# A change to a kernel

A Trainium2 kernel in raw Bass. Each change is traced through the code before it is run; then its result is given, and at the end why.

## The inputs

From the reference program:

~~~python
kernel_name = 'mk_dlrm_tower_d1_rec_r8_a581c6'
~~~

The reference program's inputs, by name, type and shape:

~~~text
r_dense_features: float32 [2048, 128]
ids: int32 [2048, 26]
tbl_0: float32 [1250, 128]
tbl_1: float32 [125000, 128]
tbl_2: float32 [12500, 128]
tbl_3: float32 [1250, 128]
tbl_4: float32 [1000, 128]
tbl_5: float32 [1250, 128]
tbl_6: float32 [1250, 128]
tbl_7: float32 [12500, 128]
tbl_8: float32 [1250, 128]
tbl_9: float32 [1000, 128]
tbl_10: float32 [1250, 128]
tbl_11: float32 [1000, 128]
tbl_12: float32 [1000, 128]
tbl_13: float32 [12500, 128]
tbl_14: float32 [1000, 128]
tbl_15: float32 [1250, 128]
tbl_16: float32 [1250, 128]
tbl_17: float32 [12500, 128]
tbl_18: float32 [12500, 128]
tbl_19: float32 [1250, 128]
tbl_20: float32 [1000, 128]
tbl_21: float32 [1000, 128]
tbl_22: float32 [1250, 128]
tbl_23: float32 [12500, 128]
tbl_24: float32 [12500, 128]
tbl_25: float32 [1000, 128]
W_top1: float32 [607, 512]
b_top1: float32 [512]
W_top2: float32 [512, 256]
b_top2: float32 [256]
W_top3: float32 [256, 1]
~~~

## The kernel

This version passes the check below.

~~~python
from contextlib import ExitStack
import concourse.bass as bass
from concourse import mybir
BATCH, DIM = 2048, 128
ROWS = (1250, 125000, 12500, 1250, 1000, 1250, 1250, 12500, 1250, 1000, 1250, 1000, 1000, 12500, 1000, 1250,
        1250, 12500, 12500, 1250, 1000, 1000, 1250, 12500, 12500, 1000)
FIELDS = len(ROWS)
SHORT, LONG = 1000, 1250
LONGS = [f for f in range(FIELDS) if ROWS[f] == LONG][:2]
ONE_HOT = [f for f in range(FIELDS) if ROWS[f] == SHORT] + LONGS
GATHERED = [f for f in range(FIELDS) if f not in ONE_HOT]
PART_ROWS = 125
EVEN_ROWS = PART_ROWS // 16 * 16
VECTORS = FIELDS + 1
DENSE = VECTORS - 1
PAIRS = VECTORS * (VECTORS - 1) // 2
DELTAS = VECTORS // 2
TILE = 128
TILES = 2
CHUNK = TILES * TILE
CHUNKS = BATCH // CHUNK
ALL_TILES = CHUNKS * TILES
BANK = 512
QUADS = 4
COUPLE = 2
PRODUCT = COUPLE * VECTORS
HALF_ARRAY = 64
PRODUCT_ROWS = HALF_ARRAY + PRODUCT
CHUNK_GROUPS = CHUNK // QUADS
STEP_GROUPS = 8
TILE_STEPS = TILE // QUADS // STEP_GROUPS
CHUNK_STEPS = TILES * TILE_STEPS
BATCH_VECTORS = BANK // TILE
TILE_ROWS = len(GATHERED)
TILE_BATCHES = -(-TILE_ROWS // BATCH_VECTORS)
CHUNK_BATCHES = TILES * TILE_BATCHES
RING = 32
TILE_SLOTS = 3
PAIR = BANK // CHUNK
HOT = len(ONE_HOT)
HOT_PAIRS = HOT // PAIR
PARTS = [ROWS[ONE_HOT[PAIR * j]] // PART_ROWS for j in range(HOT_PAIRS)]
FIRST_PART = [PAIR * sum(PARTS[:j]) for j in range(HOT_PAIRS + 1)]
FIRST_MASK = [sum(PARTS[:j]) for j in range(HOT_PAIRS + 1)]
MASKS = FIRST_MASK[-1]
MASK_RING = 8
ID_RING = 5
BANKS = 4
KINDS = [ROWS[SHORT_] // PART_ROWS for SHORT_ in (ONE_HOT[0], ONE_HOT[-1])]
HIDDEN1, HIDDEN2 = 512, 256
PAIR_TILES = 3
PAIR_ROWS = PAIRS // PAIR_TILES
KTILES = PAIR_TILES + 1
MTILES1, MTILES2 = HIDDEN1 // 128, HIDDEN2 // 128
WRAP = VECTORS + DELTAS - 1
SLOT = QUADS * CHUNK_GROUPS
SLOTS = VECTORS * WRAP + (VECTORS + 1) * (VECTORS - 1) + 1
FIRST_SLOT = VECTORS * (WRAP - DELTAS)
SCRATCH_DMAS = 2 * QUADS
def tile_batch(b):
    return range(b * BATCH_VECTORS, min((b + 1) * BATCH_VECTORS, TILE_ROWS))
def batch_of_row(g):
    return g // TILE_ROWS * TILE_BATCHES + g % TILE_ROWS // BATCH_VECTORS
def part_of(h, k):
    j, m = divmod(h, PAIR)
    return FIRST_PART[j] + m * PARTS[j] + k
def build(nc, dense, ids, ids_of_field, tables, w1, b1, w2, b2, w3, out):
    fp32, fp32r, int32 = mybir.dt.float32, mybir.dt.float32r, mybir.dt.int32
    ALU, ACT = mybir.AluOpType, mybir.ActivationFunctionType
    scratch = [nc.dram_tensor(f"scratch{n}", (SLOTS, QUADS, CHUNK_GROUPS), fp32, kind="Internal").ap()
               for n in range(2)]
    with ExitStack() as ctx:
        def sb(name, shape, dt=fp32):
            return ctx.enter_context(nc.sbuf_tensor(name, shape, dt))
        def ps(name, shape):
            return ctx.enter_context(nc.psum_tensor(name, shape, fp32))
        def sem(name):
            return ctx.enter_context(nc.semaphore(name))
        identity = sb("identity", [128, 128])
        row_of_int = sb("row_of_int", [128, sum(KINDS)], int32)
        ids_sb = sb("ids_sb", [TILE, ALL_TILES, FIELDS], int32)
        hot_ids = sb("hot_ids", [128, ID_RING, PAIR * CHUNK], int32)
        masks = sb("masks", [PART_ROWS, MASK_RING, PAIR * CHUNK], fp32r)
        high = sb("high", [PART_ROWS, FIRST_PART[-1], DIM], fp32r)
        low = sb("low", [PART_ROWS, FIRST_PART[-1], DIM], fp32r)
        rows = sb("rows", [TILE, RING, DIM])
        vectors = sb("vectors", [DIM, TILE_SLOTS * TILE, VECTORS])
        products = sb("products", [128, PRODUCT, CHUNK_GROUPS])
        dense_sb = sb("dense_sb", [DIM, 2, CHUNK])
        features = sb("features", [128, KTILES, CHUNK])
        w1_sb = sb("w1_sb", [128, KTILES, HIDDEN1])
        w2_sb = sb("w2_sb", [128, MTILES1, HIDDEN2])
        w3_sb = sb("w3_sb", [128, MTILES2])
        b1_sb = sb("b1_sb", [128, MTILES1])
        b2_sb = sb("b2_sb", [128, MTILES2])
        hidden1 = sb("hidden1", [128, MTILES1, CHUNK])
        hidden2 = sb("hidden2", [128, MTILES2, CHUNK])
        y_sb = hidden2[0:1, 1, :]
        w1_again = hidden2[:, :, :].rearrange("p m n -> p (m n)")
        spare = ((vectors[:, 2 * TILE:3 * TILE, :].rearrange("p s v -> p (s v)"), (0, 1, 8)),
                 (products[:, :, :].rearrange("p x g -> p (x g)"), (2, 3, 9)),
                 (w1_sb[:, :, :].rearrange("p k n -> p (k n)"), (4, 5)),
                 (features[:, :, :].rearrange("p k n -> p (k n)"), (6,)),
                 (hidden1[:, :, :].rearrange("p k n -> p (k n)"), (7,)))
        def stage(h):
            for place, hs in spare:
                if h in hs:
                    at = sum(PARTS[before // PAIR] for before in hs[:hs.index(h)]) * DIM
                    return place[:, at:at + PARTS[h // PAIR] * DIM].rearrange("p (k d) -> p k d", d=DIM)
        moved = ps("moved", [128, BANK])
        banks = ps("banks", [128, BANKS, BANK])
        mlp = ps("mlp", [128, 2, BANK])
        row_of = ps("row_of", [128, BANK])
        ids_loaded = [sem(f"ids_loaded{n}") for n in range(2)]
        hot_ids_loaded = [sem(f"hot_ids_loaded{n}") for n in range(ID_RING)]
        dense_loaded = [sem(f"dense_loaded{n}") for n in range(2)]
        table_loaded = [sem(f"table_loaded{n}") for n in range(HOT)]
        weights_loaded = sem("weights_loaded")
        constants_made = sem("constants_made")
        rows_loaded = [sem(f"rows_loaded{b}") for b in range(CHUNK_BATCHES)]
        rows_numbered = sem("rows_numbered")
        high_made = sem("high_made")
        low_made = sem("low_made")
        weights_summed = sem("weights_summed")
        mask_made = sem("mask_made")
        mask_used = sem("mask_used")
        pair_kept = sem("pair_kept")
        dense_placed = sem("dense_placed")
        dense_kept = sem("dense_kept")
        batch_ready = sem("batch_ready")
        batch_kept = sem("batch_kept")
        step_ready = sem("step_ready")
        step_kept = sem("step_kept")
        scratch_written = sem("scratch_written")
        pairs_loaded = sem("pairs_loaded")
        first_ready = sem("first_ready")
        first_kept = sem("first_kept")
        second_ready = sem("second_ready")
        second_kept = sem("second_kept")
        y_ready = sem("y_ready")
        y_kept = sem("y_kept")
        out_written = sem("out_written")
        WEIGHTS = 7
        CONSTANTS = 4
        def of_tile(t):
            return t % TILE_SLOTS * TILE
        def of_chunk(c, v, count):
            first, second = of_tile(TILES * c), of_tile(TILES * c + 1)
            whole = vectors[:, first:first + 1, v:v + 1]
            return bass.AP(whole.tensor, whole.offset,
                           [list(whole.ap[0]), [1, count], [(second - first) * VECTORS, TILES], [VECTORS, TILE]])
        block = ctx.enter_context(nc.Block())
        @block.sync
        def _(sp):
            def load_ids(n, tiles):
                sp.dma_start(ids_sb[:, tiles, :],
                             ids[tiles.start * TILE:tiles.stop * TILE, :].rearrange("(t p) f -> p t f", p=TILE))\
                    .then_inc(ids_loaded[n], 16)
            def load_table(h):
                table, parts = tables[ONE_HOT[h]], PARTS[h // PAIR]
                for p in (slice(0, EVEN_ROWS), slice(EVEN_ROWS, PART_ROWS)):
                    sp.dma_start(stage(h)[p, :, :],
                                 table[p.start * parts:p.stop * parts, :].rearrange("(p k) d -> p k d", k=parts))\
                        .then_inc(table_loaded[h], 16)
            def load_hot_ids(c, j):
                n = c * HOT_PAIRS + j
                if c >= CHUNKS:
                    return
                if n >= ID_RING:
                    c_, j_ = divmod(n - ID_RING, HOT_PAIRS)
                    sp.wait_ge(mask_made, c_ * MASKS + FIRST_MASK[j_ + 1])
                sp.dma_start(hot_ids[:, n % ID_RING, :],
                             ids_of_field[c:c + 1, j * PAIR * CHUNK:(j + 1) * PAIR * CHUNK]
                             .broadcast_to([128, PAIR * CHUNK])).then_inc(hot_ids_loaded[n % ID_RING], 16)
            def load_dense(c):
                if c >= CHUNKS:
                    return
                if c >= 2:
                    sp.wait_ge(dense_kept, c - 1)
                sp.dma_start(dense_sb[:, c % 2, :], dense[c * DIM:(c + 1) * DIM, :]).then_inc(dense_loaded[c % 2], 16)
            def write_products(c):
                sp.wait_ge(step_kept, (c + 1) * CHUNK_STEPS)
                if c >= 2:
                    sp.wait_ge(pairs_loaded, 16 * (c - 1))
                for q in range(QUADS):
                    couple, s = divmod(q, COUPLE)
                    block_row, block_column = HALF_ARRAY * couple + VECTORS * s, VECTORS * (COUPLE - 1 - s)
                    for rows_, columns, slot in (
                        ((0, VECTORS - 1), (0, VECTORS - 1), VECTORS * (WRAP - VECTORS + 1)),
                        ((DELTAS + 1, VECTORS), (VECTORS - DELTAS, VECTORS), (VECTORS + 1) * (DELTAS + 1)),
                    ):
                        height, width = rows_[1] - rows_[0], columns[1] - columns[0]
                        into = bass.AP(scratch[c % 2].tensor, slot * SLOT + q * CHUNK_GROUPS,
                                       [[(VECTORS + 1) * SLOT, height], [VECTORS * SLOT, width], [1, CHUNK_GROUPS]])
                        sp.dma_start(into, products[block_row + rows_[0]:block_row + rows_[1],
                                                    block_column + columns[0]:block_column + columns[1], :])\
                            .then_inc(scratch_written, 16)
            def load_pairs(c):
                sp.wait_ge(scratch_written, 16 * SCRATCH_DMAS * (c + 1))
                if c:
                    sp.wait_ge(first_ready, MTILES1 * c)
                sp.dma_start(features[0:PAIR_ROWS, 0:PAIR_TILES, :],
                             scratch[c % 2][FIRST_SLOT:FIRST_SLOT + PAIRS, :, :]
                             .rearrange("(k p) q g -> p k (q g)", p=PAIR_ROWS)).then_inc(pairs_loaded, 16)
            def store_y(c):
                if c < 0:
                    return
                sp.wait_ge(y_kept, c + 1)
                sp.dma_start(out[c * CHUNK:(c + 1) * CHUNK, :].rearrange("b o -> o b"), y_sb).then_inc(out_written, 16)
            load_ids(0, slice(0, TILES))
            load_hot_ids(0, 0)
            load_table(0)
            load_table(1)
            load_ids(1, slice(TILES, ALL_TILES))
            load_hot_ids(0, 1)
            load_table(2)
            load_table(3)
            load_hot_ids(0, 2)
            load_table(4)
            load_table(5)
            load_dense(0)
            load_table(6)
            load_table(7)
            load_hot_ids(0, 3)
            load_table(8)
            load_table(9)
            load_hot_ids(0, 4)
            sp.wait_ge(low_made, HOT)
            for into, source in (
                (w1_sb[0:PAIR_ROWS, 0:PAIR_TILES, :], w1[0:PAIRS, :].rearrange("(k p) n -> p k n", p=PAIR_ROWS)),
                (w1_sb[:, PAIR_TILES, :], w1[PAIRS:PAIRS + DIM, :]),
                (w1_again, w1[PAIRS + DIM:PAIRS + 2 * DIM, :]),
                (w2_sb[:, :, :], w2.rearrange("(k p) n -> p k n", p=128)),
                (w3_sb[:, :], w3),
                (b1_sb[:, :], b1),
                (b2_sb[:, :], b2),
            ):
                sp.dma_start(into, source).then_inc(weights_loaded, 16)
            load_dense(1)
            for j in range(HOT_PAIRS):
                load_hot_ids(1, j)
            def chunk(i):
                write_products(i - 1)
                load_pairs(i - 1)
                load_hot_ids(i + 1, 0)
                load_hot_ids(i + 1, 1)
                load_dense(i + 1)
                store_y(i - 2)
                load_hot_ids(i + 1, 2)
                load_hot_ids(i + 1, 3)
                load_hot_ids(i + 1, 4)
            for i in range(1, CHUNKS):
                chunk(i)
            write_products(CHUNKS - 1)
            load_pairs(CHUNKS - 1)
            store_y(CHUNKS - 2)
            store_y(CHUNKS - 1)
            sp.wait_ge(out_written, 16 * CHUNKS)
        @block.gpsimd
        def _(pool):
            nc.gpsimd.memset(identity[:, :], 0.0).then_inc(constants_made, 1)
            for n, parts in enumerate(KINDS):
                first = sum(KINDS[:n])
                nc.gpsimd.iota(row_of_int[:, first:first + parts], pattern=[[1, parts]], base=0,
                               channel_multiplier=parts)\
                    .then_inc(constants_made, 1)
            pool.wait_ge(constants_made, CONSTANTS - 1)
            nc.gpsimd.affine_select(out=identity[:, :], in_=identity[:, :], compare_op=ALU.not_equal, fill=1.0,
                                    base=0, pattern=[[-1, 128]], channel_multiplier=1).then_inc(constants_made, 1)
            def gather(tile, b):
                last = tile * TILE_ROWS + tile_batch(b)[-1]
                if last >= RING:
                    pool.wait_ge(batch_ready, batch_of_row(last - RING) + 1)
                for v in tile_batch(b):
                    f = GATHERED[v]
                    pool.indirect_dma_start(
                        rows[:, (tile * TILE_ROWS + v) % RING, :], None, tables[f][:, :],
                        bass.IndirectOffsetOnAxis(ap=ids_sb[:, tile, f:f + 1], axis=0),
                    ).then_inc(rows_loaded[tile % TILES * TILE_BATCHES + b], 16)
            for tile in range(ALL_TILES):
                if tile == 0:
                    pool.wait_ge(ids_loaded[0], 16)
                if tile == TILES:
                    pool.wait_ge(ids_loaded[1], 16)
                for b in range(TILE_BATCHES):
                    gather(tile, b)
        @block.tensor
        def _(pe):
            def turn(t, b):
                if t >= ALL_TILES:
                    return
                n = t * TILE_BATCHES + b
                batch = tile_batch(b)
                pe.wait_ge(rows_loaded[t % TILES * TILE_BATCHES + b], (t // TILES + 1) * 16 * len(batch))
                if n:
                    pe.wait_ge(batch_kept, n)
                for m, v in enumerate(batch):
                    last = nc.tensor.transpose(moved[:, m * TILE:(m + 1) * TILE],
                                               rows[:, (t * TILE_ROWS + v) % RING, :], identity[:, :])
                last.then_inc(batch_ready, 1)
            def look_up(c, j):
                if c == 0:
                    pe.wait_ge(low_made, PAIR * (j + 1))
                elif j < BANKS:
                    pe.wait_ge(step_kept, (c - 1) * CHUNK_STEPS + max(range(j, CHUNK_STEPS, BANKS)) + 1)
                if j >= BANKS:
                    pe.wait_ge(pair_kept, c * HOT_PAIRS + j - BANKS + 1)
                for k in range(PARTS[j]):
                    mask = c * MASKS + FIRST_MASK[j] + k
                    pe.wait_ge(mask_made, mask + 1)
                    for m in range(PAIR):
                        for part in (high, low):
                            last = nc.tensor.matmul(banks[:, j % BANKS, m * CHUNK:(m + 1) * CHUNK], part[:, part_of(j * PAIR + m, k), :],
                                                    masks[:, mask % MASK_RING, m * CHUNK:(m + 1) * CHUNK],
                                                    start=(part is high and m == 0 and k == 0),
                                                    stop=(part is low and m == PAIR - 1 and k == PARTS[j] - 1))
                    last.then_inc(mask_used, 1)
            def multiply(c, s):
                n = c * CHUNK_STEPS + s
                if s == 0:
                    pe.wait_ge(batch_kept, c * CHUNK_BATCHES + TILE_BATCHES)
                    pe.wait_ge(pair_kept, (c + 1) * HOT_PAIRS)
                    pe.wait_ge(dense_placed, c + 1)
                if s == TILE_STEPS:
                    pe.wait_ge(batch_kept, (c + 1) * CHUNK_BATCHES)
                if s >= BANKS:
                    pe.wait_ge(step_kept, n + 1 - BANKS)
                t, of_step = divmod(s, TILE_STEPS)
                for g in range(STEP_GROUPS):
                    at = of_tile(c * TILES + t) + (of_step * STEP_GROUPS + g) * QUADS
                    for couple in range(QUADS // COUPLE):
                        two = vectors[:, at + couple * COUPLE:at + (couple + 1) * COUPLE, :]\
                            .rearrange("d s v -> d (s v)")
                        to = couple * HALF_ARRAY
                        last = nc.tensor.matmul(banks[to:to + PRODUCT, s % BANKS, g * PRODUCT:(g + 1) * PRODUCT],
                                                two, two, start=True, stop=True, tile_position=(0, to))
                last.then_inc(step_ready, 1)
            def first_layer(c, m):
                if c < 0:
                    return
                if m == 0:
                    pe.wait_ge(pairs_loaded, 16 * (c + 1))
                    pe.wait_ge(dense_kept, c + 1)
                    if c == 0:
                        pe.wait_ge(weights_summed, 1)
                    else:
                        pe.wait_ge(second_kept, MTILES2 * c)
                        pe.wait_ge(y_kept, c)
                if m >= 2:
                    pe.wait_ge(first_kept, MTILES1 * c + m - 1)
                for k in range(KTILES):
                    height = PAIR_ROWS if k < PAIR_TILES else DIM
                    last = nc.tensor.matmul(mlp[:, m % 2, 0:CHUNK], w1_sb[0:height, k, m * 128:(m + 1) * 128],
                                            features[0:height, k, :], start=(k == 0), stop=(k == KTILES - 1))
                last.then_inc(first_ready, 1)
            def second_layer(c, m):
                if c < 0:
                    return
                if m == 0:
                    pe.wait_ge(first_kept, MTILES1 * (c + 1))
                for k in range(MTILES1):
                    last = nc.tensor.matmul(mlp[:, m, 0:CHUNK], w2_sb[:, k, m * 128:(m + 1) * 128], hidden1[:, k, :],
                                            start=(k == 0), stop=(k == MTILES1 - 1))
                last.then_inc(second_ready, 1)
            def last_layer(c):
                if c < 0:
                    return
                pe.wait_ge(second_kept, MTILES2 * (c + 1))
                for m in range(MTILES2):
                    last = nc.tensor.matmul(mlp[0:1, 0, 0:CHUNK], w3_sb[:, m:m + 1], hidden2[:, m, :],
                                            start=(m == 0), stop=(m == MTILES2 - 1))
                last.then_inc(y_ready, 1)
            def first_chunk():
                look_up(0, 0)
                turn(0, 0)
                look_up(0, 1)
                turn(0, 1)
                look_up(0, 2)
                turn(0, 2)
                look_up(0, 3)
                turn(0, 3)
                turn(1, 0)
                look_up(0, 4)
                turn(1, 1)
                multiply(0, 0)
                multiply(0, 1)
                turn(1, 2)
                multiply(0, 2)
                multiply(0, 3)
                turn(1, 3)
                multiply(0, 4)
                multiply(0, 5)
                turn(2, 0)
                multiply(0, 6)
                multiply(0, 7)
                turn(2, 1)
            def chunk(i):
                a_now, b_now, a_next = TILES * i, TILES * i + 1, TILES * (i + 1)
                c = i - 1 if i < CHUNKS - 1 else -1
                look_up(i, 0)
                turn(a_now, 2)
                last_layer(i - 2)
                look_up(i, 1)
                turn(a_now, 3)
                look_up(i, 2)
                turn(b_now, 0)
                look_up(i, 3)
                turn(b_now, 1)
                look_up(i, 4)
                first_layer(c, 0)
                multiply(i, 0)
                first_layer(c, 1)
                turn(b_now, 2)
                multiply(i, 1)
                multiply(i, 2)
                first_layer(c, 2)
                turn(b_now, 3)
                multiply(i, 3)
                first_layer(c, 3)
                multiply(i, 4)
                turn(a_next, 0)
                multiply(i, 5)
                second_layer(c, 0)
                multiply(i, 6)
                turn(a_next, 1)
                second_layer(c, 1)
                multiply(i, 7)
            pe.wait_ge(constants_made, CONSTANTS)
            first_chunk()
            for i in range(1, CHUNKS):
                chunk(i)
            for c in (CHUNKS - 2, CHUNKS - 1):
                for m in range(MTILES1):
                    first_layer(c, m)
                for m in range(MTILES2):
                    second_layer(c, m)
                last_layer(c)
        @block.vector
        def _(dve):
            def split(h):
                dve.wait_ge(high_made, h + 1)
                p = slice(part_of(h, 0), part_of(h, PARTS[h // PAIR]))
                nc.vector.tensor_tensor(low[:, p, :], stage(h)[0:PART_ROWS, :, :], high[:, p, :].bitcast(fp32),
                                        ALU.subtract).then_inc(low_made, 1)
            def make_masks(c, j):
                n = c * HOT_PAIRS + j
                dve.wait_ge(hot_ids_loaded[n % ID_RING], 16 * (n // ID_RING + 1))
                for k in range(PARTS[j]):
                    mask = c * MASKS + FIRST_MASK[j] + k
                    if mask >= MASK_RING:
                        dve.wait_ge(mask_used, mask + 1 - MASK_RING)
                    row = sum(KINDS[:KINDS.index(PARTS[j])]) + k
                    nc.vector.tensor_tensor(masks[:, mask % MASK_RING, :], hot_ids[0:PART_ROWS, n % ID_RING, :],
                                            row_of[0:PART_ROWS, row:row + 1].broadcast_to([PART_ROWS, PAIR * CHUNK]),
                                            ALU.is_equal).then_inc(mask_made, 1)
            def place_dense(c):
                if c >= 1:
                    dve.wait_ge(step_ready, c * CHUNK_STEPS)
                dve.wait_ge(dense_loaded[c % 2], 16 * (c // 2 + 1))
                nc.vector.tensor_copy(of_chunk(c, DENSE, 1),
                                      dense_sb[:, c % 2, :].rearrange("d (v t s) -> d v t s", v=1, t=TILES))\
                    .then_inc(dense_placed, 1)
            def keep_dense(c):
                if c:
                    dve.wait_ge(first_ready, MTILES1 * c)
                else:
                    dve.wait_ge(low_made, HOT)
                dve.wait_ge(dense_loaded[c % 2], 16 * (c // 2 + 1))
                nc.vector.tensor_copy(features[:, PAIR_TILES, :].rearrange("d (q g) -> d q g", q=QUADS),
                                      dense_sb[:, c % 2, :].rearrange("d (g q) -> d q g", q=QUADS))\
                    .then_inc(dense_kept, 1)
            dve.wait_ge(constants_made, CONSTANTS)
            nc.vector.tensor_copy(row_of[:, 0:sum(KINDS)], row_of_int[:, :]).then_inc(rows_numbered, 1)
            dve.wait_ge(rows_numbered, 1)
            make_masks(0, 0)
            split(0)
            split(1)
            for j in range(1, HOT_PAIRS):
                split(PAIR * j)
                split(PAIR * j + 1)
                make_masks(0, j)
            place_dense(0)
            dve.wait_ge(weights_loaded, 16 * WEIGHTS)
            nc.vector.tensor_tensor(w1_sb[:, PAIR_TILES, :], w1_sb[:, PAIR_TILES, :], w1_again[:, :],
                                    ALU.add).then_inc(weights_summed, 1)
            for i in range(1, CHUNKS):
                make_masks(i, 0)
                place_dense(i)
                make_masks(i, 1)
                keep_dense(i - 1)
                for j in range(2, HOT_PAIRS):
                    make_masks(i, j)
            keep_dense(CHUNKS - 1)
        @block.scalar
        def _(act):
            def round_table(h):
                act.wait_ge(table_loaded[h], 32)
                p = slice(part_of(h, 0), part_of(h, PARTS[h // PAIR]))
                nc.scalar.activation(high[:, p, :], stage(h)[0:PART_ROWS, :, :], ACT.Copy).then_inc(high_made, 1)
            def keep_pair(c, j):
                if j == 0 and c >= 1:
                    act.wait_ge(step_ready, c * CHUNK_STEPS)
                act.wait_ge(mask_used, c * MASKS + FIRST_MASK[j + 1])
                nc.scalar.activation(of_chunk(c, TILE_ROWS + j * PAIR, PAIR),
                                     banks[:, j % BANKS, :].rearrange("d (v t s) -> d v t s", v=PAIR, t=TILES), ACT.Copy)\
                    .then_inc(pair_kept, 1)
            def keep_batch(t, b):
                if t >= ALL_TILES:
                    return
                n = t * TILE_BATCHES + b
                batch = tile_batch(b)
                at = of_tile(t)
                if b == 0 and t == TILE_SLOTS - 1:
                    act.wait_ge(low_made, HOT)
                if b == 0 and t >= TILE_SLOTS:
                    act.wait_ge(step_ready, (t - TILE_SLOTS + 1) * TILE_STEPS)
                act.wait_ge(batch_ready, n + 1)
                nc.scalar.activation(
                    vectors[:, at:at + TILE, batch[0]:batch[-1] + 1].rearrange("d s v -> d v s"),
                    moved[:, 0:len(batch) * TILE].rearrange("d (v s) -> d v s", s=TILE), ACT.Copy)\
                    .then_inc(batch_kept, 1)
            def keep_step(c, s):
                n = c * CHUNK_STEPS + s
                first = s * STEP_GROUPS
                if n == 0:
                    act.wait_ge(low_made, HOT)
                if s == 0 and c:
                    act.wait_ge(scratch_written, 16 * SCRATCH_DMAS * c)
                act.wait_ge(step_ready, n + 1)
                nc.scalar.activation(
                    products[0:PRODUCT_ROWS, ::-1, first:first + STEP_GROUPS].rearrange("p x g -> p g x"),
                    banks[0:PRODUCT_ROWS, s % BANKS, 0:STEP_GROUPS * PRODUCT]
                    .rearrange("p (g x) -> p g x", g=STEP_GROUPS),
                    ACT.Copy).then_inc(step_kept, 1)
            def keep_first(c, m):
                if c < 0:
                    return
                if m == 0 and c:
                    act.wait_ge(second_ready, MTILES2 * c)
                act.wait_ge(first_ready, MTILES1 * c + m + 1)
                nc.scalar.activation(hidden1[:, m, :], mlp[:, m % 2, 0:CHUNK], ACT.Relu, bias=b1_sb[:, m:m + 1])\
                    .then_inc(first_kept, 1)
            def keep_second(c, m):
                if c < 0:
                    return
                if m == 0:
                    if c == 0:
                        act.wait_ge(weights_summed, 1)
                    else:
                        act.wait_ge(out_written, 16 * c)
                act.wait_ge(second_ready, MTILES2 * c + m + 1)
                nc.scalar.activation(hidden2[:, m, :], mlp[:, m, 0:CHUNK], ACT.Relu, bias=b2_sb[:, m:m + 1])\
                    .then_inc(second_kept, 1)
            def keep_y(c):
                if c < 0:
                    return
                act.wait_ge(y_ready, c + 1)
                nc.scalar.activation(
                    y_sb.rearrange("o (g q) -> o q g", q=QUADS),
                    mlp[0:1, 0, 0:CHUNK].rearrange("o (q g) -> o q g", q=QUADS), ACT.Copy).then_inc(y_kept, 1)
            def first_chunk():
                round_table(0)
                round_table(1)
                round_table(2)
                round_table(3)
                keep_pair(0, 0)
                keep_batch(0, 0)
                round_table(4)
                round_table(5)
                keep_pair(0, 1)
                keep_batch(0, 1)
                round_table(6)
                round_table(7)
                keep_pair(0, 2)
                keep_batch(0, 2)
                round_table(8)
                round_table(9)
                keep_pair(0, 3)
                keep_batch(0, 3)
                keep_batch(1, 0)
                keep_pair(0, 4)
                keep_batch(1, 1)
                keep_step(0, 0)
                keep_step(0, 1)
                keep_batch(1, 2)
                keep_step(0, 2)
                keep_step(0, 3)
                keep_batch(1, 3)
                keep_step(0, 4)
                keep_step(0, 5)
                keep_batch(2, 0)
                keep_step(0, 6)
                keep_step(0, 7)
                keep_batch(2, 1)
            def chunk(i):
                a_now, b_now, a_next = TILES * i, TILES * i + 1, TILES * (i + 1)
                c = i - 1 if i < CHUNKS - 1 else -1
                keep_pair(i, 0)
                keep_batch(a_now, 2)
                keep_y(i - 2)
                keep_pair(i, 1)
                keep_batch(a_now, 3)
                keep_pair(i, 2)
                keep_batch(b_now, 0)
                keep_pair(i, 3)
                keep_batch(b_now, 1)
                keep_pair(i, 4)
                keep_first(c, 0)
                keep_step(i, 0)
                keep_first(c, 1)
                keep_batch(b_now, 2)
                keep_step(i, 1)
                keep_step(i, 2)
                keep_first(c, 2)
                keep_batch(b_now, 3)
                keep_step(i, 3)
                keep_first(c, 3)
                keep_step(i, 4)
                keep_batch(a_next, 0)
                keep_step(i, 5)
                keep_second(c, 0)
                keep_step(i, 6)
                keep_batch(a_next, 1)
                keep_second(c, 1)
                keep_step(i, 7)
            first_chunk()
            act.wait_ge(weights_loaded, 16 * WEIGHTS)
            for i in range(1, CHUNKS):
                chunk(i)
            for c in (CHUNKS - 2, CHUNKS - 1):
                for m in range(MTILES1):
                    keep_first(c, m)
                for m in range(MTILES2):
                    keep_second(c, m)
                keep_y(c)
def _w1_order():
    at = {}
    for a in range(VECTORS):
        for b in range(a + 1, VECTORS):
            at[a, b] = DIM + len(at)
    reference = [f + 1 for f in GATHERED + ONE_HOT] + [0]
    order = []
    for delta in range(DELTAS, 0, -1):
        for i in range(VECTORS):
            a, b = reference[i], reference[(i + delta) % VECTORS]
            order.append(at[min(a, b), max(a, b)])
    return order + list(range(DIM)) + list(range(DIM + PAIRS, DIM + PAIRS + DIM))
def kernel(**inputs):
    import numpy as _np
    import concourse.bacc as _bacc
    from concourse import mybir as _mybir
    from concourse.bass_utils import run_bass_kernel_spmd as _run
    nc = _bacc.Bacc("TRN2", target_bir_lowering=False, num_devices=1)
    arrays = {}
    def declare(name, a):
        arrays[f"in_{name}_dram"] = _np.ascontiguousarray(a)
        return nc.dram_tensor(f"in_{name}_dram", a.shape, _mybir.dt.from_np(a.dtype), kind="ExternalInput").ap()
    def chunk_by_chunk(a):
        return a.reshape(CHUNKS, CHUNK, -1).transpose(0, 2, 1)
    dense = declare("dense", chunk_by_chunk(_np.asarray(inputs["r_dense_features"])).reshape(CHUNKS * DIM, CHUNK))
    ids = declare("ids", inputs["ids"])
    ids_of_field = declare("ids_of_field",
                           chunk_by_chunk(_np.asarray(inputs["ids"])[:, ONE_HOT]).reshape(CHUNKS, -1))
    tables = [declare(f"tbl_{f}", inputs[f"tbl_{f}"]) for f in range(FIELDS)]
    w1 = declare("w1", _np.asarray(inputs["W_top1"])[_w1_order()])
    def columns(name):
        return declare(name, _np.asarray(inputs[name]).reshape(-1, 128).T)
    rest = [columns("b_top1"), declare("W_top2", inputs["W_top2"]), columns("b_top2"), columns("W_top3")]
    out = nc.dram_tensor("out_0_dram", (BATCH, 1), _mybir.dt.float32, kind="ExternalOutput").ap()
    build(nc, dense, ids, ids_of_field, tables, w1, *rest, out)
    r = _run(nc, [arrays], core_ids=[0])
    return r.results[0]["out_0_dram"]
~~~

## The check

Each version is built for the chip and then run in the instruction-level simulator with its race detector on. The run must end, and the outputs must be finite and agree with the reference within bounds. A version can fail by a data race, a semaphore race, a deadlock, NaN or inf, wrong values, a read of memory that it has not written, or a refusal by the build. The simulator fills memory that was never written with NaN and refuses most reads of bytes that still belong to an earlier tile.

## Change 1, to the kernel above

~~~diff
--- before.py
+++ after.py
@@ -6,7 +6,7 @@
         1250, 12500, 12500, 1250, 1000, 1000, 1250, 12500, 12500, 1000)
 FIELDS = len(ROWS)
 SHORT, LONG = 1000, 1250
-LONGS = [f for f in range(FIELDS) if ROWS[f] == LONG][:2]
+LONGS = [f for f in range(FIELDS) if ROWS[f] == LONG][:1]
 ONE_HOT = [f for f in range(FIELDS) if ROWS[f] == SHORT] + LONGS
 GATHERED = [f for f in range(FIELDS) if f not in ONE_HOT]
 PART_ROWS = 125
@@ -30,17 +30,19 @@
 STEP_GROUPS = 8
 TILE_STEPS = TILE // QUADS // STEP_GROUPS
 CHUNK_STEPS = TILES * TILE_STEPS
-BATCH_VECTORS = BANK // TILE
+BATCH_SIZES = (4, 4, 3, 3, 3)
 TILE_ROWS = len(GATHERED)
-TILE_BATCHES = -(-TILE_ROWS // BATCH_VECTORS)
+TILE_BATCHES = len(BATCH_SIZES)
+assert sum(BATCH_SIZES) == TILE_ROWS
 CHUNK_BATCHES = TILES * TILE_BATCHES
-RING = 32
+RING = 42
 TILE_SLOTS = 3
 PAIR = BANK // CHUNK
 HOT = len(ONE_HOT)
-HOT_PAIRS = HOT // PAIR
+HOT_PAIRS = -(-HOT // PAIR)
+WIDTHS = [min(PAIR, HOT - PAIR * j) for j in range(HOT_PAIRS)]
 PARTS = [ROWS[ONE_HOT[PAIR * j]] // PART_ROWS for j in range(HOT_PAIRS)]
-FIRST_PART = [PAIR * sum(PARTS[:j]) for j in range(HOT_PAIRS + 1)]
+FIRST_PART = [sum(WIDTHS[n] * PARTS[n] for n in range(j)) for j in range(HOT_PAIRS + 1)]
 FIRST_MASK = [sum(PARTS[:j]) for j in range(HOT_PAIRS + 1)]
 MASKS = FIRST_MASK[-1]
 MASK_RING = 8
@@ -58,9 +60,11 @@
 FIRST_SLOT = VECTORS * (WRAP - DELTAS)
 SCRATCH_DMAS = 2 * QUADS
 def tile_batch(b):
-    return range(b * BATCH_VECTORS, min((b + 1) * BATCH_VECTORS, TILE_ROWS))
+    first = sum(BATCH_SIZES[:b])
+    return range(first, first + BATCH_SIZES[b])
 def batch_of_row(g):
-    return g // TILE_ROWS * TILE_BATCHES + g % TILE_ROWS // BATCH_VECTORS
+    tile, v = divmod(g, TILE_ROWS)
+    return tile * TILE_BATCHES + max(b for b in range(TILE_BATCHES) if tile_batch(b)[0] <= v)
 def part_of(h, k):
     j, m = divmod(h, PAIR)
     return FIRST_PART[j] + m * PARTS[j] + k
@@ -98,7 +102,7 @@
         y_sb = hidden2[0:1, 1, :]
         w1_again = hidden2[:, :, :].rearrange("p m n -> p (m n)")
         spare = ((vectors[:, 2 * TILE:3 * TILE, :].rearrange("p s v -> p (s v)"), (0, 1, 8)),
-                 (products[:, :, :].rearrange("p x g -> p (x g)"), (2, 3, 9)),
+                 (products[:, :, :].rearrange("p x g -> p (x g)"), (2, 3)),
                  (w1_sb[:, :, :].rearrange("p k n -> p (k n)"), (4, 5)),
                  (features[:, :, :].rearrange("p k n -> p (k n)"), (6,)),
                  (hidden1[:, :, :].rearrange("p k n -> p (k n)"), (7,)))
@@ -169,9 +173,9 @@
                 if n >= ID_RING:
                     c_, j_ = divmod(n - ID_RING, HOT_PAIRS)
                     sp.wait_ge(mask_made, c_ * MASKS + FIRST_MASK[j_ + 1])
-                sp.dma_start(hot_ids[:, n % ID_RING, :],
-                             ids_of_field[c:c + 1, j * PAIR * CHUNK:(j + 1) * PAIR * CHUNK]
-                             .broadcast_to([128, PAIR * CHUNK])).then_inc(hot_ids_loaded[n % ID_RING], 16)
+                first, size = j * PAIR * CHUNK, WIDTHS[j] * CHUNK
+                sp.dma_start(hot_ids[:, n % ID_RING, 0:size],
+                             ids_of_field[c:c + 1, first:first + size].broadcast_to([128, size])).then_inc(hot_ids_loaded[n % ID_RING], 16)
             def load_dense(c):
                 if c >= CHUNKS:
                     return
@@ -223,7 +227,6 @@
             load_table(7)
             load_hot_ids(0, 3)
             load_table(8)
-            load_table(9)
             load_hot_ids(0, 4)
             sp.wait_ge(low_made, HOT)
             for into, source in (
@@ -300,7 +303,7 @@
                 last.then_inc(batch_ready, 1)
             def look_up(c, j):
                 if c == 0:
-                    pe.wait_ge(low_made, PAIR * (j + 1))
+                    pe.wait_ge(low_made, PAIR * j + WIDTHS[j])
                 elif j < BANKS:
                     pe.wait_ge(step_kept, (c - 1) * CHUNK_STEPS + max(range(j, CHUNK_STEPS, BANKS)) + 1)
                 if j >= BANKS:
@@ -308,12 +311,12 @@
                 for k in range(PARTS[j]):
                     mask = c * MASKS + FIRST_MASK[j] + k
                     pe.wait_ge(mask_made, mask + 1)
-                    for m in range(PAIR):
+                    for m in range(WIDTHS[j]):
                         for part in (high, low):
                             last = nc.tensor.matmul(banks[:, j % BANKS, m * CHUNK:(m + 1) * CHUNK], part[:, part_of(j * PAIR + m, k), :],
                                                     masks[:, mask % MASK_RING, m * CHUNK:(m + 1) * CHUNK],
                                                     start=(part is high and m == 0 and k == 0),
-                                                    stop=(part is low and m == PAIR - 1 and k == PARTS[j] - 1))
+                                                    stop=(part is low and m == WIDTHS[j] - 1 and k == PARTS[j] - 1))
                     last.then_inc(mask_used, 1)
             def multiply(c, s):
                 n = c * CHUNK_STEPS + s
@@ -377,23 +380,25 @@
                 turn(0, 1)
                 look_up(0, 2)
                 turn(0, 2)
+                turn(0, 3)
                 look_up(0, 3)
-                turn(0, 3)
+                turn(0, 4)
                 turn(1, 0)
                 look_up(0, 4)
                 turn(1, 1)
                 multiply(0, 0)
+                turn(1, 2)
                 multiply(0, 1)
-                turn(1, 2)
+                turn(1, 3)
                 multiply(0, 2)
+                turn(1, 4)
                 multiply(0, 3)
-                turn(1, 3)
                 multiply(0, 4)
+                turn(2, 0)
                 multiply(0, 5)
-                turn(2, 0)
                 multiply(0, 6)
+                turn(2, 1)
                 multiply(0, 7)
-                turn(2, 1)
             def chunk(i):
                 a_now, b_now, a_next = TILES * i, TILES * i + 1, TILES * (i + 1)
                 c = i - 1 if i < CHUNKS - 1 else -1
@@ -403,20 +408,22 @@
                 look_up(i, 1)
                 turn(a_now, 3)
                 look_up(i, 2)
+                turn(a_now, 4)
+                look_up(i, 3)
                 turn(b_now, 0)
-                look_up(i, 3)
+                look_up(i, 4)
                 turn(b_now, 1)
-                look_up(i, 4)
                 first_layer(c, 0)
                 multiply(i, 0)
+                turn(b_now, 2)
                 first_layer(c, 1)
-                turn(b_now, 2)
                 multiply(i, 1)
+                turn(b_now, 3)
+                first_layer(c, 2)
                 multiply(i, 2)
-                first_layer(c, 2)
-                turn(b_now, 3)
+                turn(b_now, 4)
+                first_layer(c, 3)
                 multiply(i, 3)
-                first_layer(c, 3)
                 multiply(i, 4)
                 turn(a_next, 0)
                 multiply(i, 5)
@@ -450,8 +457,10 @@
                     if mask >= MASK_RING:
                         dve.wait_ge(mask_used, mask + 1 - MASK_RING)
                     row = sum(KINDS[:KINDS.index(PARTS[j])]) + k
-                    nc.vector.tensor_tensor(masks[:, mask % MASK_RING, :], hot_ids[0:PART_ROWS, n % ID_RING, :],
-                                            row_of[0:PART_ROWS, row:row + 1].broadcast_to([PART_ROWS, PAIR * CHUNK]),
+                    size = WIDTHS[j] * CHUNK
+                    nc.vector.tensor_tensor(masks[:, mask % MASK_RING, 0:size],
+                                            hot_ids[0:PART_ROWS, n % ID_RING, 0:size],
+                                            row_of[0:PART_ROWS, row:row + 1].broadcast_to([PART_ROWS, size]),
                                             ALU.is_equal).then_inc(mask_made, 1)
             def place_dense(c):
                 if c >= 1:
@@ -476,8 +485,8 @@
             split(0)
             split(1)
             for j in range(1, HOT_PAIRS):
-                split(PAIR * j)
-                split(PAIR * j + 1)
+                for m in range(WIDTHS[j]):
+                    split(PAIR * j + m)
                 make_masks(0, j)
             place_dense(0)
             dve.wait_ge(weights_loaded, 16 * WEIGHTS)
@@ -501,8 +510,9 @@
                 if j == 0 and c >= 1:
                     act.wait_ge(step_ready, c * CHUNK_STEPS)
                 act.wait_ge(mask_used, c * MASKS + FIRST_MASK[j + 1])
-                nc.scalar.activation(of_chunk(c, TILE_ROWS + j * PAIR, PAIR),
-                                     banks[:, j % BANKS, :].rearrange("d (v t s) -> d v t s", v=PAIR, t=TILES), ACT.Copy)\
+                nc.scalar.activation(of_chunk(c, TILE_ROWS + j * PAIR, WIDTHS[j]),
+                                     banks[:, j % BANKS, 0:WIDTHS[j] * CHUNK]
+                                     .rearrange("d (v t s) -> d v t s", v=WIDTHS[j], t=TILES), ACT.Copy)\
                     .then_inc(pair_kept, 1)
             def keep_batch(t, b):
                 if t >= ALL_TILES:
@@ -573,25 +583,26 @@
                 round_table(7)
                 keep_pair(0, 2)
                 keep_batch(0, 2)
+                keep_batch(0, 3)
                 round_table(8)
-                round_table(9)
                 keep_pair(0, 3)
-                keep_batch(0, 3)
+                keep_batch(0, 4)
                 keep_batch(1, 0)
                 keep_pair(0, 4)
                 keep_batch(1, 1)
                 keep_step(0, 0)
+                keep_batch(1, 2)
                 keep_step(0, 1)
-                keep_batch(1, 2)
+                keep_batch(1, 3)
                 keep_step(0, 2)
+                keep_batch(1, 4)
                 keep_step(0, 3)
-                keep_batch(1, 3)
                 keep_step(0, 4)
+                keep_batch(2, 0)
                 keep_step(0, 5)
-                keep_batch(2, 0)
                 keep_step(0, 6)
+                keep_batch(2, 1)
                 keep_step(0, 7)
-                keep_batch(2, 1)
             def chunk(i):
                 a_now, b_now, a_next = TILES * i, TILES * i + 1, TILES * (i + 1)
                 c = i - 1 if i < CHUNKS - 1 else -1
@@ -601,20 +612,22 @@
                 keep_pair(i, 1)
                 keep_batch(a_now, 3)
                 keep_pair(i, 2)
+                keep_batch(a_now, 4)
+                keep_pair(i, 3)
                 keep_batch(b_now, 0)
-                keep_pair(i, 3)
+                keep_pair(i, 4)
                 keep_batch(b_now, 1)
-                keep_pair(i, 4)
                 keep_first(c, 0)
                 keep_step(i, 0)
+                keep_batch(b_now, 2)
                 keep_first(c, 1)
-                keep_batch(b_now, 2)
                 keep_step(i, 1)
+                keep_batch(b_now, 3)
+                keep_first(c, 2)
                 keep_step(i, 2)
-                keep_first(c, 2)
-                keep_batch(b_now, 3)
+                keep_batch(b_now, 4)
+                keep_first(c, 3)
                 keep_step(i, 3)
-                keep_first(c, 3)
                 keep_step(i, 4)
                 keep_batch(a_next, 0)
                 keep_step(i, 5)
~~~

### Trace

1. The diff in order.
- LONGS keeps one field, so ONE_HOT has 9 fields and GATHERED has 17.
- BATCH_SIZES (4, 4, 3, 3, 3) replaces fixed batches of four; TILE_BATCHES 5, CHUNK_BATCHES 10, RING 42.
- WIDTHS, HOT_PAIRS, FIRST_PART, `tile_batch` and `batch_of_row` are rewritten for an odd last pair.
- `spare` and the table loads, rounds and splits lose table 9.
- `load_hot_ids`, `make_masks`, `look_up` and `keep_pair` use WIDTHS[j].
- The tensor and scalar queues interleave five batches per tile instead of four.
- Indirectly touched: `rows`, `rows_loaded`, `batch_ready`, and the gathers on gpsimd.

2. Constants. The fields with 1000 rows are 4, 9, 11, 12, 14, 20, 21, 25, which is 8; with field 0, HOT = 9. TILE_ROWS = 17, and 4+4+3+3+3 = 17, so the assert holds. WIDTHS = 2, 2, 2, 2, 1. PARTS = 8, 8, 8, 8, 10. FIRST_PART = 0, 16, 32, 48, 64, 74. FIRST_MASK = 0, 8, 16, 24, 32, 42. KINDS = [8, 10], since ONE_HOT[-1] is field 0. `batch_of_row(16)` is batch 4, and `batch_of_row(17)` is 5. These agree.

3. Space. `rows` grows by 10*128*4 = 5120 B per partition; `high` and `low` each shrink from 84 to 74 parts, 5120 B each. The net change is a saving. Semaphores change by +2 for `rows_loaded` and -1 for `table_loaded`.

4. Staging of table 8. `stage(8)` starts at (8+8)*128 = 2048 and takes 1280, ending at 3328 of 128*27 = 3456. Its first later overwrite there is `keep_batch(2, 0)`, which has `act.wait_ge(low_made, HOT)` with HOT = 9, and split(8) makes the ninth increment. Closed.

5. The half-width pair. For j = 4, first = 2048 and size = 256, ending at 2304 = 9*256, the row length of `ids_of_field`. `make_masks` writes `masks[..., 0:256]`, and `look_up` reads only m = 0, columns 0 to 255. Are there unwritten columns read in the bank? `keep_pair` reads `0:WIDTHS[j] * CHUNK` = 256 columns. In bank 0 the first matmul has start=True and later ones accumulate; the next user, `multiply`, waits `pair_kept`. For full pairs, m = 1 begins without start, into bits that m = 0 cleared, and overwrites, as the Trainium skill's PSUM page describes. The vector column is 17+8 = 25, and DENSE is 26. The reordering in `_w1_order` follows the same lists. Closed.

6. Order of PE against ACT. First chunk, PE: turns (0,2), (0,3), look_up 3, (0,4), (1,0), look_up 4, (1,1), multiply 0, (1,2), multiply 1, and so on. ACT: batches (0,2), (0,3), round 8, pair 3, (0,4), (1,0), pair 4, (1,1), step 0, (1,2), step 1. They match. `multiply(0, 4)` needs `batch_kept` 10; turn(1, 4) precedes multiply(0, 3). In chunk 1, `multiply(1, 0)` needs 15, which turn(2, 4) supplies after look_up 2; multiply(1, 4) needs 20, and turn(3, 4) precedes multiply 3. `first_layer(c, 2)` needs keep_first 0, which stands earlier on ACT. Could round 8 block? It waits for its own table, and split(8) follows make_masks(0, 3), whose ring waits need look_up 2 and 3; look_up 3 needs `low_made` 8, already split. No cycle.

7. Slot reuse in `rows`. The gather waits `batch_ready` for the batch that holds row last-42. For tile 2, b = 2, last = 34+10 = 44, so row 2 is in batch 0 and the wait is for 1. Rows 42 to 44 land in slots 0 to 2, which batch 0 has finished with. At tile 15, b = 4, last = 271 and row 229 = 13*17+8 is in batch 2 of tile 13, so slots 17 to 19 of that lap are free. The data slots are safe.

8. The semaphores of those gathers. They are `rows_loaded[tile % TILES * TILE_BATCHES + b]`, so tiles t and t+2 share one. Their rows lie 2*17 = 34 apart. Before the change, 2*16 = 32 equalled RING, so the slot wait also forced batch b of tile t to have been transposed, hence its wait passed, before tile t+2 could increment. Does that still hold with 34 against 42?

9. Run it. Tile 0, b = 0: four gathers, +64 on rows_loaded[0]. Tile 1: last is at most 33, no wait. Tile 2, b = 0: last = 34+3 = 37, below 42, so `if last >= RING:` skips the wait. Four more gathers add 64 to rows_loaded[0]. PE's `turn(0, 0)` waits `rows_loaded[0] >= 64`. The only wait ahead of tile 2 on gpsimd is `ids_loaded[1]`, from a load that does not depend on PE. So eight gathers may be in flight on one semaphore while PE waits for 64.

10. Does some later entry restore the order? Tile 2, b = 1: last = 41, no wait. b = 2: waits `batch_ready` 1, yet shares a semaphore with tile 0's batch 2. b = 3: last 47, row 5, wait 2. b = 4: last 50, row 8, wait 3, while tile 0's batch 4 is the fifth. In the middle, tile 8, b = 4: last 152, row 110 = 6*17+8, batch 2 of tile 6; batch 4 of tile 6 need not have been turned. The gap persists in every lap: the wait is always for row 8 places before the last row of the same batch of tile t.

11. Could the queue order supply what is missing? The Trainium skill's DMA page says that nothing orders DMAs across the 16 engines, that each engine posts its own +1, and that two DMAs in flight on one semaphore let a later one's early engine increments fill the count; it calls for one semaphore per in-flight slot. So 64 can be reached with part of tile 0's rows still missing. Gathers on one gpsimd queue are issued in order, which is not completion order. If the simulator treated that queue as completing in order, the first 64 would come from tile 0 alone; the printed lines do not settle that.

12. Among the other cumulative DMA semaphores, `hot_ids_loaded` has five, one per pair position, with a `mask_made` wait before reuse; `dense_loaded` has `dense_kept`; `scratch_written` is waited for in full per chunk. Only `rows_loaded` loses its guard.

13. Weighing. Shapes, space, half pair, staging and queue order close. The fault is that increments of tile t+2 can meet the wait for tile t, from tile 2, batch 0 on. It follows on every lap by missing order, and would be reported as a semaphore race; the unordered read of `rows` by the transpose is its consequence. The forecast is a semaphore race, with some doubt over whether the detector sees completions within one queue as ordered.

Verdict before the run: it fails with a semaphore race (chance of passing: 18 in 100).

### Result

The version failed with a semaphore race.

~~~text
SemaphoreRace: Pool (I-402) increments semaphore 120:rows_loaded0 from 64 to 80 and is not ordered after PE (I-1227)'s wait for it >= 64, which can be met by Pool (I-299) (incremented it to 16), Pool (I-302) (incremented it to 32), Pool (I-305) (incremented it to 48), Pool (I-308) (incremented it to 64) and also by Pool (I-302) (incremented it to 32), Pool (I-305) (incremented it to 48), Pool (I-308) (incremented it to 64) and this update: on hardware the wait may pass after either.
~~~

## Trying a fix

Steps 8 and 9 found this fault. I-299 to I-308 are the four gathers of tile 0, batch 0; I-402 is the first of tile 2, batch 0, and lifts `rows_loaded0` from 64 to 80. I-1227 is the wait for 64 in `turn(0, 0)`. Three semaphore sets put sharers 51 rows apart, beyond RING = 42.

~~~diff
--- before.py
+++ after.py
@@ -122,5 +122,5 @@
         weights_loaded = sem("weights_loaded")
         constants_made = sem("constants_made")
-        rows_loaded = [sem(f"rows_loaded{b}") for b in range(CHUNK_BATCHES)]
+        rows_loaded = [sem(f"rows_loaded{b}") for b in range(TILE_SLOTS * TILE_BATCHES)]
         rows_numbered = sem("rows_numbered")
         high_made = sem("high_made")
@@ -280,5 +280,5 @@
                         rows[:, (tile * TILE_ROWS + v) % RING, :], None, tables[f][:, :],
                         bass.IndirectOffsetOnAxis(ap=ids_sb[:, tile, f:f + 1], axis=0),
-                    ).then_inc(rows_loaded[tile % TILES * TILE_BATCHES + b], 16)
+                    ).then_inc(rows_loaded[tile % TILE_SLOTS * TILE_BATCHES + b], 16)
             for tile in range(ALL_TILES):
                 if tile == 0:
@@ -295,5 +295,5 @@
                 n = t * TILE_BATCHES + b
                 batch = tile_batch(b)
-                pe.wait_ge(rows_loaded[t % TILES * TILE_BATCHES + b], (t // TILES + 1) * 16 * len(batch))
+                pe.wait_ge(rows_loaded[t % TILE_SLOTS * TILE_BATCHES + b], (t // TILE_SLOTS + 1) * 16 * len(batch))
                 if n:
                     pe.wait_ge(batch_kept, n)
~~~

Tiles t and t+3 now share a semaphore. The slot wait of tile t+3 names the batch holding row last-42, nine rows after the last row of tile t's same batch, so PE has passed that wait. Tile 3, batch 0 waits for row 12, batch 3 of tile 0. Both sides use the same index, and the count divides by TILE_SLOTS. Five more semaphores are the new risk; a fault hidden elsewhere in the reordered queues is the remaining one. Chance of passing: 90 in 100.

The patched version passed the check.

The run confirms that three semaphore sets cure the fault for the checker; the patched version was not run on a chip. The slot waits are as before, so RING = 42 and the gathers' lead over PE stay, and no order is added. The price is five semaphores, fifteen in place of ten. The three edits were only tested together. The printed code shows no other place to mend.

## Why change 1 failed

The Trainium skill's DMA page says that DMAs in flight on one semaphore can fill each other's count, and the message reports that case here. On a semaphore that gathers raise, an increment that a wait does not count must be ordered after that wait or after the increments that it counts. In the passing kernel the slot wait supplied that order, because two tiles of 16 rows equalled `RING = 32`. A chip could transpose rows not yet landed; not run.

The trace in hindsight. Steps 8 and 9 decided it, by 34 against 42 and last = 37.

Step 1 is false in listing `tile_batch` and `batch_of_row` among what is "rewritten for an odd last pair": those two follow the uneven `BATCH_SIZES`, and WIDTHS is new, not rewritten. Nothing later rests on it.

Step 6 is false in "whose ring waits need look_up 2 and 3": masks 24 to 31 wait for `mask_used` 17 to 24, which are masks 16 to 23, so look_up 2 alone. No cycle arises either way.

Step 9 is false in "The only wait ahead of tile 2 on gpsimd is `ids_loaded[1]`": waits on `constants_made` and `ids_loaded[0]` come before it too. None of the three depends on PE.

The first result settles step 11's doubt: the checker does not take Pool's queue order as completion order. The consequence in step 13, the unordered read of `rows`, is not in the message; the patched version removes it, since each wait can now be met only by its own batch's gathers and those already waited for.

To carry over. When a change alters the rows per tile, the ring size or which tiles share a semaphore, check more than that the slot is free. Something, here the slot wait, must still order each gather after the previous PE wait on the same cumulative DMA semaphore, or after the increments that this wait counts.
